# A change to a kernel

A Trainium2 kernel in raw Bass for eight cores. Each change is traced through the code before it is run; then its result is given, and at the end why.

## The kernel

This version passes the check below. Parts that the changes do not touch are left out, as marked.

~~~python
from contextlib import ExitStack
import numpy as np
import concourse.bass as bass
import concourse.mybir as mybir
from concourse.bass_utils import run_bass_kernel_spmd
from concourse.alu_op_type import AluOpType as ALU
F32 = mybir.dt.float32
BF16 = mybir.dt.bfloat16
I32 = mybir.dt.int32
AF = mybir.ActivationFunctionType
AX = mybir.AxisListType
D = 1024
T = 2048
DI = 2048
NH = 32
KC = 8
TILE = 512
# ... lines 18 to 30 left out
def phase_A(nc, main, G):
    ntiles = T // TILE
    NQ = 4
    NG = 6
    NS = 8
    NU = 50
    P = Scope(nc, main, "pA_")
    xr, sid, sidb = G["xr"], G["sid"], G["sidb"]
    def ext(name, shape):
        return nc.dram_tensor(name, shape, F32, kind="ExternalInput").ap()
    W = ext("A_W", [NU, 128, 1024])
    convT = ext("A_convT", [128, 64])
    cbT = ext("A_cbT", [128, 16])
    nscT = ext("A_nscT", [128, 8])
    alog = ext("A_alog", [NH, 1])
    dtbias = ext("A_dtbias", [NH, 1])
    late = ext("A_late", [128, TILE])
# ... lines 48 to 54 stand in the diff
    rstd = P.sb("rstd", [128, TILE], F32)
    rms = P.sb("rms", [128, TILE], F32)
    ptmp = [P.sb(f"ptmp{i}", [128, TILE], F32) for i in range(2)]
    sbm = [P.sb(f"sbm{i}", [128, TILE + 4], BF16) for i in range(4)]
    halo = P.sb("halo", [128, 64], BF16)
# ... lines 60 to 62 left out
    Xd = [P.sb(f"Xd{i}", [128, 16 * 192], BF16) for i in range(2)]
    X2 = P.sb("X2", [128, DI], BF16)
    eb = [P.sb(f"eb{i}", [128, TILE], F32) for i in range(2)]
    CE = [P.sb(f"CE{i}", [128, TILE], BF16) for i in range(4)]
    Rh = P.sb("Rh", [72, NH * 128], BF16)
# ... lines 68 to 70 left out
    ring = [P.sb(f"ring{i}", [128, 1024], BF16) for i in range(NS)]
    R0 = P.sb("R0", [NH, TILE], F32)
    R1 = P.sb("R1", [NH, TILE], F32)
    R2 = P.sb("R2", [NH, TILE], F32)
    R3 = P.sb("R3", [NH, TILE], F32)
# ... lines 76 to 78 left out
    msb = P.sb("msb", [128, 320], F32)
    BT = P.sb("BT", [128, 256], BF16)
    eLd = P.sb("eLd", [NH, 64], F32)
    slate = P.sb("slate", [128, TILE], BF16)
    spick = P.sb("spick", [NH, 16], F32)
    shalf = P.sb("shalf", [NH, 128], F32)
    ones32 = P.sb("ones32", [NH, 128], F32)
    zero32 = P.sb("zero32", [NH, 1], F32)
    scw = P.sb("scw", [128, 64], F32)
    scb = P.sb("scb", [128, 16], F32)
    snsc = P.sb("snsc", [128, 8], F32)
    salog = P.sb("salog", [NH, 1], F32)
    sdtb = P.sb("sdtb", [NH, 1], F32)
    negA = P.sb("negA", [NH, 1], F32)
    epsr = P.sb("epsr", [128, 1], F32)
    U = Scope(nc, main, "pAu_")
# ... lines 95 to 97 left out
    U = Scope(nc, main, "pAv_")
    xq = [U.sb(f"xq{i}", [128, TILE], BF16) for i in range(4)]
    t1 = [U.sb(f"t1_{i}", [128, TILE], F32) for i in range(2)]
    U.close()
    eps = G["eps"]
    onesD = G["onesD"]
    U = Scope(nc, main, "pAp_")
    bank = [U.ps(f"bank{i}", [128, 512], F32) for i in range(8)]
    U.close()
    U = Scope(nc, main, "pAq_")
    bankb = [U.ps(f"bankb{i}", [128, 1024], BF16) for i in range(8)]
# ... lines 109 to 117 stand in the diff
    def nth_E(m):
# ... lines 119 to 124 stand in the diff
            return S["p_pj"], 18 * i + u + 1
        if u < 34:
            return S["p_gt"], 16 * i + u - 17
        return S["p_o" if u % 2 else "p_w"], 8 * i + (u - 34) // 2 + 1
    def bcast(ap, shape, axis):
        return ap.unsqueeze(axis).broadcast_to(shape)
    def sp(e):
        xv = xr[:].rearrange("p (c t) -> p c t", c=KC)
        xi = G["x_in"].rearrange("(c p) t -> p c t", p=128)
        e.dma_start(xv[:, 0:4, 0:TILE], xi[:, 0:4, 0:TILE]).then_inc(S["d_x0"], 16)
        e.dma_start(xv[:, 4:8, 0:TILE], xi[:, 4:8, 0:TILE]).then_inc(S["d_x0b"], 16)
        for i in range(ntiles):
            for u in range(NU):
                n = NU * i + u
                if i == 0 and u in CASTS:
                    e.wait_ge(S["d_c%d" % CASTS.index(u)], 16)
                if u == 18:
                    e.wait_ge(S["v_dt"], 10 * i + 8)
# ... lines 143 to 146 left out
                    for l in range(2):
                        for q in range(NQ):
                            e.dma_start(Rh[64 + 2 * q + l:65 + 2 * q + l, :].rearrange("l (h t) -> l h t", h=NH),
                                        Lst[32 * l:32 * l + 32, q * 128:(q + 1) * 128]).then_inc(S["d_L"], 16)
                if u == 24 and i + 1 < ntiles:
                    e.dma_start(xv[:, :, (i + 1) * TILE:(i + 2) * TILE],
                                xi[:, :, (i + 1) * TILE:(i + 2) * TILE]).then_inc(S["d_x%d" % (i + 1)], 16)
                if n >= NS:
                    e.wait_ge(*unit_used(n - NS))
                e.dma_start(ring[n % NS][:], wt[u]).then_inc(S["d_w%d" % (n % NS)], 16)
    def norm_sums(e, i, j):
        n = 16 * i + j
        if n >= 4:
            e.wait_ge(S["p_st"], n - 3)
        e.activation(xq[n % 4][:], x_tile(i, j // 2), AF.Square if j % 2 else AF.Copy).then_inc(S["a_xq"], 1)
    def norm_scales(e, i):
        b = 6 * i
        e.wait_ge(S["p_st"], 16 * i + 15)
        if i > 0:
            e.wait_ge(S["g_res"], 24 * i)
            e.wait_ge(S["v_xn"], 16 * i)
        e.activation(mean[:], stat[0][:, 0:TILE], AF.Copy).then_inc(S["a_ln"], 1)
        e.wait_ge(S["a_ln"], b + 1)
        e.activation(rms[:], mean[:], AF.Square).then_inc(S["a_ln"], 1)
        e.wait_ge(S["v_ln"], 4 * i + 1)
        e.activation(rstd[:], var[:], AF.Ln, bias=eps[:, 0:1]).then_inc(S["a_ln"], 1)
        e.wait_ge(S["a_ln"], b + 3)
        e.activation(rstd[:], rstd[:], AF.Exp, scale=-0.5).then_inc(S["a_ln"], 1)
# ... lines 175 to 184 left out
    def gate_silu(e, i, j):
        n = 16 * i + j
        r = 21 + j if j < NG else j - NG
        e.wait_ge(S["p_gt"], n + 1)
        if n >= NG:
            e.wait_ge(S["v_yg"], n - NG + 1)
        e.activation(sg[n % NG][:], bank[r % 6][:, 0:TILE], AF.Silu).then_inc(S["a_gt"], 1)
# ... lines 192 to 213 left out
    def act(e):
# ... lines 215 to 230 left out
        for i in range(ntiles):
# ... lines 232 to 240 left out
            e.activation(R1[:], R1[:], AF.Exp, scale=-1.0).then_inc(S["a_dt"], 1)
            e.wait_ge(S["a_dt"], 7 * i + 3)
            e.activation(R1[:], R1[:], AF.Ln, bias=1.0).then_inc(S["a_dt"], 1)
            e.wait_ge(S["p_pj"], 18 * i + 2)
            if i > 0:
                e.wait_ge(S["g_CE"], 16 * i)
            e.activation(C2[:], bank[1][:, 0:TILE], AF.Copy).then_inc(S["a_pj"], 1)
            for c in range(16):
                n = 16 * i + c
                src = bank[(2 + c) % 6]
                e.wait_ge(S["p_pj"], 18 * i + 3 + c)
                if n >= 4:
                    e.wait_ge(S["v_cv"], 5 * (n - 3))
                e.activation(sbm[n % 4][:, 3:3 + TILE], src[:, 0:TILE], AF.Copy).then_inc(S["a_cx"], 1)
                if n >= 2:
                    e.wait_ge(S["a_cv"], n - 1)
                e.activation(cvt[n % 2][:], src[:, 0:TILE], AF.Identity, scale=scw[:, 4 * c + 3:4 * c + 4],
                             bias=scb[:, c:c + 1]).then_inc(S["a_pj"], 1)
                if c == 1:
                    e.wait_ge(S["v_dt"], 10 * i + 7)
                    if i > 0:
                        e.wait_ge(S["p_E"], 48 * i)
                        e.wait_ge(S["d_L"], 128 * i)
                    e.activation(Lst[0:32, :], R2[:], AF.Copy, scale=-1.0).then_inc(S["a_dt"], 1)
                    e.activation(R1[:], R2[:], AF.Exp).then_inc(S["a_dt"], 1)
                if c == 2:
                    e.wait_ge(S["v_dt"], 10 * i + 9)
                    e.activation(R3[:], R3[:], AF.Exp).then_inc(S["a_dt"], 1)
# ... lines 269 to 271 left out
            e.wait_ge(S["p_ms"], 2 * i + 1)
            if i > 0:
                e.wait_ge(S["p_sU"], 4 * i)
            e.activation(BT[:], bankb[2][:, 0:256], AF.Copy).then_inc(S["a_bt"], 1)
            for j in range(NG):
                gate_silu(e, i, j)
            for p in range(4):
                exp_L(e, i, p)
            for m in range(32):
# ... lines 281 to 284 left out
                if m >= 2 and m % 2 == 0 and m // 2 + 3 < 16:
                    exp_L(e, i, m // 2 + 3)
                if m >= 3 and m % 2 == 1:
                    y_out(e, i, (m - 3) // 2)
                if m % 8 == 5 and 4 * i + m // 8 < 4 * ntiles - 1:
# ... lines 290 to 301 stand in the diff
        b = 4 * i
        e.wait_ge(S["p_st"], 16 * i + 16)
        e.wait_ge(S["a_ln"], 6 * i + 2)
        e.tensor_tensor(var[:], stat[1][:, 0:TILE], rms[:], ALU.subtract).then_inc(S["v_ln"], 1)
        e.wait_ge(S["a_ln"], 6 * i + 4)
        e.tensor_tensor(rms[:], rstd[:], rstd[:], ALU.mult).then_inc(S["v_ln"], 1)
        e.wait_ge(S["v_ln"], b + 2)
        e.tensor_tensor(var[:], rms[:], var[:], ALU.mult).then_inc(S["v_ln"], 1)
        e.wait_ge(S["a_ln"], 6 * i + 6)
# ... lines 311 to 324 stand in the diff
        e.wait_ge(S["a_dt"], 7 * i + 2)
        e.tensor_scalar(R0[:], R0[:], sdtb[:, 0:1], 0.0, ALU.add, ALU.max).then_inc(S["v_dt"], 1)
        e.wait_ge(S["a_dt"], 7 * i + 4)
        e.wait_ge(S["v_dt"], b + 1)
        e.tensor_tensor(R0[:], R0[:], R1[:], ALU.add).then_inc(S["v_dt"], 1)
        e.wait_ge(S["v_dt"], b + 2)
        e.tensor_scalar(R1[:], R0[:], negA[:, 0:1], None, ALU.mult, ALU.bypass).then_inc(S["v_dt"], 1)
        e.wait_ge(S["v_dt"], b + 3)
        for q in range(NQ):
            e.tensor_tensor_scan(R2[:, q * 128:(q + 1) * 128], ones32[:], R1[:, q * 128:(q + 1) * 128],
                                 zero32[:, 0:1], ALU.mult, ALU.add).then_inc(S["v_dt"], 1)
    def dt_second(e, i):
        e.wait_ge(S["a_dt"], 7 * i + 5)
        e.wait_ge(S["v_dt"], 10 * i + 7)
        e.scalar_tensor_tensor(Lst[32:64, :], R2[:], -1.0, Lst[0:32, :], ALU.mult,
                               ALU.subtract).then_inc(S["v_dt"], 1)
        L4 = R2[:].rearrange("p (q t) -> p q t", q=NQ)
        e.tensor_tensor(R3[:].rearrange("p (q t) -> p q t", q=NQ), L4[:, :, 127:128].broadcast_to([NH, NQ, 128]),
                        L4, ALU.subtract).then_inc(S["v_dt"], 1)
        e.wait_ge(S["a_dt"], 7 * i + 6)
        e4 = R1[:].rearrange("p (q t) -> p q t", q=NQ)
        e.tensor_tensor(eLd[:].rearrange("p (q j) -> p q j", q=NQ), bcast(spick[:], [NH, NQ, 16], 1),
                        e4[:, :, 127:128].broadcast_to([NH, NQ, 16]), ALU.mult).then_inc(S["v_dt"], 1)
    def conv(e, i, c):
# ... lines 349 to 352 left out
        e.tensor_copy(src[:, 0:3], hal).then_inc(S["v_cv"], 1)
        e.wait_ge(S["a_cx"], n + 1)
        e.wait_ge(S["a_pj"], 18 * i + 3 + c)
        for k in range(3):
            e.wait_ge(S["v_cv"], b + 1 + k)
# ... lines 358 to 383 stand in the diff
        e.memset(epsr[:], 1e-6)
        e.memset(halo[:], 0.0)
        e.memset(state[:], 0.0)
        e.memset(Xd[0][:], 0.0)
# ... lines 388 to 396 stand in the diff
        for i in range(ntiles):
            dt_first(e, i)
            for c in range(16):
                conv(e, i, c)
                if c == 0:
                    dt_second(e, i)
            e.wait_ge(S["p_ms"], 2 * i + 1)
            if i > 0:
                e.wait_ge(S["g_dec"], 4 * i)
            e.tensor_copy(msb[:], bank[0][:, 0:320]).then_inc(S["v_ms"], 1)
# ... lines 407 to 413 stand in the diff
                e.wait_ge(S["a_E"], 48 * i + nth_E(m) + 1)
                if 32 * i + m >= 4:
                    e.wait_ge(S["p_y"], 32 * i + m - 3)
                e.tensor_tensor(Mb[m % 4][:].rearrange("p (h t) -> p h t", h=4),
                                Ef[m % 3][:].rearrange("p (h t) -> p h t", h=4),
                                bcast(Gm[:, q * 128:(q + 1) * 128], [128, 4, 128], 1),
                                ALU.mult).then_inc(S["v_M"], 1)
                if g == 2:
                    e.wait_ge(S["p_sU"], n + 1)
                    e.wait_ge(S["g_dec"], n + 1)
# ... lines 424 to 431 stand in the diff
                hj = hb[:, j * TILE:(j + 1) * TILE]
# ... lines 433 to 459 stand in the diff
                tmp = ptmp[c % 2]
                if c == 0:
                    e.wait_ge(S["a_ln"], 6 * i + 4)
                e.tensor_tensor(tmp[:], x_tile(i, c), mean[:], ALU.subtract).then_inc(S["g_res"], 1)
                e.wait_ge(S["g_res"], b + 1)
                e.tensor_tensor(tmp[:], tmp[:], rstd[:], ALU.mult).then_inc(S["g_res"], 1)
# ... lines 466 to 472 stand in the diff
                q = pc // 4
                n = 4 * i + q
                if pc % 4 == 2:
                    e.wait_ge(S["v_ms"], 2 * i + 1)
                    if n >= 1:
                        e.wait_ge(S["v_st"], 2 * n)
                        e.wait_ge(S["a_sb"], 2 * n)
# ... lines 480 to 490 stand in the diff
                e.tensor_tensor(CE[m % 4][:].rearrange("p (j t) -> p j t", j=4),
                                eb[m % 2][:].rearrange("p (j t) -> p j t", j=4),
                                bcast(C2[:, q * 128:(q + 1) * 128], [128, 4, 128], 1),
                                ALU.mult).then_inc(S["g_CE"], 1)
    def norm_pe(e, i, j):
        e.wait_ge(S["a_xq"], 16 * i + j + 1)
        e.matmul(stat[j % 2][:, 0:TILE], onesD[:], xq[(16 * i + j) % 4][:], start=(j < 2),
                 stop=(j >= 14)).then_inc(S["p_st"], 1)
    def project(e, i, u, dst):
        n = NU * i + u
        e.wait_ge(S["d_w%d" % (n % NS)], 16 * (n // NS + 1))
        for k in range(KC):
            op = e.matmul(dst[:, 0:TILE], ring[n % NS][:, k * 128:(k + 1) * 128], xn[:, k * TILE:(k + 1) * TILE],
# ... lines 504 to 508 left out
    def exponents(e, i, m):
# ... lines 510 to 512 left out
        e.matmul(bank[s % 2][:, 0:TILE], Lst[:, q * 128:(q + 1) * 128], Rh[:, g * 512:(g + 1) * 512],
                 start=True, stop=False)
        e.matmul(bank[s % 2][:, 0:TILE], sidb[:], slate[:], start=False, stop=True).then_inc(S["p_E"], 1)
    def rows_L(e, i, p):
# ... lines 517 to 519 left out
        for k in range(4):
            j = 4 * b + k
            op = e.matmul(bank[s % 2][:, k * 128:(k + 1) * 128], Rh[0:64, j * 256 + 64:j * 256 + 192],
                          Lst[0:64, q * 128:(q + 1) * 128], start=True, stop=True)
        op.then_inc(S["p_E"], 1)
    def transposes(e, i, q):
        for c in range(16):
            op = e.transpose(bankb[4 + c // 8][:, (c % 8) * 128:(c % 8 + 1) * 128],
                             hb[:, c * TILE + q * 128:c * TILE + (q + 1) * 128], sidb[:])
            if c % 8 == 7:
                op.then_inc(S["p_hT"], 1)
    def pe(e):
        id32 = sid[0:32, 0:32]
        e.wait_ge(S["v_ini"], 1)
        for j in range(16):
            norm_pe(e, 0, j)
        for i in range(ntiles):
            e.wait_ge(S["v_xn"], 16 * (i + 1))
            for u in range(18):
# ... lines 539 to 545 stand in the diff
            e.wait_ge(S["a_dt"], 7 * i + 7)
            for q in range(NQ):
                e.transpose(bank[0][:, q * 32:(q + 1) * 32], R0[:, q * 128:(q + 1) * 128], id32)
                e.transpose(bank[0][:, 128 + q * 32:160 + q * 32], R3[:, q * 128:(q + 1) * 128], id32)
            e.matmul(bank[0][:, 256:320], shalf[:], eLd[:], start=True, stop=True)
            for q in range(NQ):
                op = e.transpose(bankb[2][:, q * 64:(q + 1) * 64], Bq[:, q * 128:(q + 1) * 128], sidb[0:64, 0:64])
            op.then_inc(S["p_ms"], 1)
# ... lines 554 to 556 left out
            op.then_inc(S["p_ms"], 1)
            for j in range(NG):
                if j < 3:
                    e.wait_ge(S["a_pj"], 18 * i + 16 + j)
                elif j < 5:
                    e.wait_ge(S["v_ms"], 2 * i + j - 2)
                else:
                    e.wait_ge(S["a_bt"], i + 1)
                project(e, i, 18 + j, bank[(21 + j) % 6]).then_inc(S["p_gt"], 1)
            e.wait_ge(S["a_gt"], 16 * i + NG)
            e.wait_ge(S["a_cv"], 16 * (i + 1))
# ... lines 568 to 574 stand in the diff
            e.wait_ge(S["d_L"], 128 * (i + 1))
            for m in range(32):
                q, g = divmod(m, 8)
                n = 4 * i + q
                if m == 0:
# ... lines 580 to 589 stand in the diff
                    for b in range(2):
                        for half in range(2):
                            op = e.matmul(bank[6 + b][64 * half:64 * half + 64, 0:512], BT[:, q * 64:(q + 1) * 64],
                                          xv[:, 8 * b:8 * b + 8, half, :], start=True, stop=True)
                    op.then_inc(S["p_sU"], 1)
                    if n > 0:
                        e.wait_ge(S["a_sb"], 2 * n)
# ... lines 597 to 600 left out
                for k in range(2):
# ... lines 602 to 605 left out
                    e.matmul(dst, Xd[n % 2][:, j * 192:j * 192 + 128], M[:, 256 * k:256 * k + 128],
                             start=True, stop=False)
                    e.matmul(dst, Xd[n % 2][:, j * 192 + 64:j * 192 + 192], M[:, 256 * k + 128:256 * k + 256],
# ... lines 609 to 617 left out
                if g == 2 and q < 3:
                    e.wait_ge(S["v_X"], 2 * n + 2)
                    transposes(e, i, q + 1)
            for j in range(NG, 16):
# ... lines 622 to 624 left out
                elif r < 4:
                    e.wait_ge(S["a_y"], 16 * (i + 1))
                elif r < 6:
                    e.wait_ge(S["v_X"], 8 * (i + 1))
                else:
                    e.wait_ge(S["a_gt"], 16 * i + j - 5)
                project(e, i, 18 + j, bank[r % 6]).then_inc(S["p_gt"], 1)
                if i + 1 < ntiles and r < 8:
                    if r == 0:
                        e.wait_ge(S["v_st"], 8 * (i + 1))
                    norm_pe(e, i + 1, 2 * r)
                    norm_pe(e, i + 1, 2 * r + 1)
# ... lines 637 to 644 stand in the diff
                    for f in range(8):
# ... lines 646 to 652 stand in the diff
    return dict(sp=sp, act=act, dve=dve, pool=pool, pe=pe, end=[(S["v_o"], 8 * ntiles)])
def norm_tensors(P, G):
    return dict(onesD=G["onesD"], eps=G["eps"], xq=P.sb("xq", [128, 16 * TILE], BF16),
                m2=P.sb("m2", [128, TILE], F32), var=P.sb("var", [128, TILE], F32),
                rstd=P.sb("rstd", [128, TILE], F32), t1=[P.sb(f"t1_{i}", [128, TILE], F32) for i in range(2)])
def norm_cast(e, S, i, j, xr, L):
    if j == 0 and i > 0:
        e.wait_ge(S["p_st"], 2 * i)
    c = j // 2
    e.activation(L["xq"][:, j * TILE:(j + 1) * TILE], xr[:, c * T + i * TILE:c * T + (i + 1) * TILE],
                 AF.Square if j % 2 else AF.Copy).then_inc(S["a_xq"], 1)
def norm_pe(e, S, i, L):
    for half in range(2):
        if half == 0 and i > 0:
            e.wait_ge(S["v_xn"], 16 * i)
        for c in range(KC):
            e.wait_ge(S["a_xq"], 16 * i + 2 * c + half + 1)
# ... lines 670 to 672 left out
        op.then_inc(S["p_st"], 1)
def norm_act(e, S, i, L):
    e.wait_ge(S["p_st"], 2 * i + 1)
# ... lines 676 to 679 left out
    if i > 0:
        e.wait_ge(S["v_xn"], 16 * i)
# ... lines 682 to 684 left out
def norm_dve(e, S, i, xr, L, xn, free):
    e.wait_ge(S["p_st"], 2 * i + 2)
# ... lines 687 to 689 left out
    e.tensor_tensor(L["var"][:], L["stat"][1][:, 0:TILE], L["m2"][:], ALU.subtract).then_inc(S["v_var"], 1)
    for c in range(KC):
        xc = xr[:, c * T + i * TILE:c * T + (i + 1) * TILE]
        n = 16 * i + 2 * c
        e.tensor_tensor(L["t1"][c % 2][:], xc, L["stat"][0][:, 0:TILE], ALU.subtract).then_inc(S["v_xn"], 1)
# ... lines 695 to 698 left out
        e.wait_ge(S["v_xn"], n + 1)
        e.tensor_tensor(xn[:, c * TILE:(c + 1) * TILE], L["t1"][c % 2][:], L["rstd"][:],
                        ALU.mult).then_inc(S["v_xn"], 1)
def phase_B(nc, main, G, before):
    ntiles = T // TILE
    FF = 4096
    NFC = FF // 128
    NS = 8
    P = Scope(nc, main, "pB_")
    xr = G["xr"]
    W = nc.dram_tensor("B_W", [32, 128, 2048], F32, kind="ExternalInput").ap()
    b1T = nc.dram_tensor("B_b1T", [128, NFC], F32, kind="ExternalInput").ap()
    b2T = nc.dram_tensor("B_b2T", [128, KC], F32, kind="ExternalInput").ap()
    wt = nc.dram_tensor("B_wt_scr", [32, 128, 2048], BF16).ap()
    L = norm_tensors(P, G)
    xn = [P.sb(f"xn{i}", [128, KC * TILE], BF16) for i in range(2)]
    hb = P.sb("hb", [128, NFC * TILE], BF16)
    ring = [P.sb(f"ring{i}", [128, 2048], BF16) for i in range(NS)]
# ... lines 717 to 728 left out
    S = P.sems("d_ini d_s0 d_s1 d_s2 d_s3 d_t0 d_t1 d_w0 d_w1 d_w2 d_w3 d_w4 d_w5 d_w6 d_w7 "
               "v_ini v_rd v_sc p_sc g_lt v_tn a_xq p_st a_m2 v_var a_rs v_xn p_h a_h p_w p_o v_o")
# ... lines 731 to 779 left out
    def act(e):
# ... lines 781 to 786 left out
        for i in range(ntiles):
            for fc in range(NFC):
# ... lines 789 to 791 left out
                e.wait_ge(S["p_h"], n + 1)
# ... lines 793 to 796 left out
    def pool(e):
        for sem, v in before:
            e.wait_ge(sem, v)
        for m in range(64):
            if m == 0:
                e.wait_ge(S["v_sc"], 3)
            e.wait_ge(S["d_s%d" % (m % 4)], 16 * (16 + m // 4 + 1))
            if m >= 2:
# ... lines 805 to 810 stand in the diff
        e.memset(onesf[:], 1.0).then_inc(S["v_ini"], 1)
        for m in range(64):
            e.wait_ge(S["d_s%d" % (m % 4)], 16 * (m // 4 + 1))
            e.reduce_sum(acc[:, m:m + 1], ws[m % 4][:], axis=AX.X,
                         apply_absolute_value=True).then_inc(S["v_rd"], 1)
        e.wait_ge(S["v_rd"], 64)
        e.reduce_sum(tot[:], acc[:].rearrange("p (w m) -> p w m", w=2), axis=AX.X).then_inc(S["v_sc"], 1)
        norm_dve(e, S, 0, xr, L, xn[0], None)
        e.wait_ge(S["p_sc"], 1)
        e.tensor_scalar(thr[:], pkm[0][:, 0:2], 1.0 / (FF * D), 1e-8, ALU.mult, ALU.max).then_inc(S["v_sc"], 1)
        e.wait_ge(S["v_sc"], 2)
        e.tensor_scalar(nthr[:], thr[:], -0.5, None, ALU.mult, ALU.bypass).then_inc(S["v_sc"], 1)
        e.tensor_scalar(thr[:], thr[:], 0.5, None, ALU.mult, ALU.bypass).then_inc(S["v_sc"], 1)
        e.wait_ge(S["v_sc"], 4)
        for m in range(64):
# ... lines 826 to 829 left out
            e.scalar_tensor_tensor(wtt[m % 2][:], ws[m % 4][:], thr[:, m // 32:m // 32 + 1], wlt[m % 2][:],
                                   ALU.is_gt, ALU.subtract).then_inc(S["v_tn"], 1)
        e.wait_ge(S["d_ini"], 32)
        for i in range(ntiles):
            if i + 1 < ntiles:
                free = (S["p_h"], 32 * i) if i > 0 else None
                norm_dve(e, S, i + 1, xr, L, xn[(i + 1) % 2], free)
            for dm in range(KC):
                xc = xr[:, dm * T + i * TILE:dm * T + (i + 1) * TILE]
                e.wait_ge(S["p_o"], 8 * i + dm + 1)
                e.scalar_tensor_tensor(xc, pkm[(40 * i + 32 + dm) % 6][:, 0:TILE], sb2[:, dm:dm + 1], xc,
                                       ALU.add, ALU.add).then_inc(S["v_o"], 1)
    def pe(e):
# ... lines 843 to 845 left out
        e.wait_ge(S["v_ini"], 1)
# ... lines 847 to 849 left out
        for i in range(ntiles):
            e.wait_ge(S["v_xn"], 16 * (i + 1))
            for fc in range(NFC):
                n = 32 * i + fc // 2
                if fc % 2 == 0:
                    e.wait_ge(S["d_w%d" % (n % NS)], 16 * (n // NS + 1))
# ... lines 856 to 876 left out
    return dict(sp=sp, act=act, dve=dve, pool=pool, pe=pe, end=[(S["v_o"], 8 * ntiles)])
def phase_C(nc, main, G, before):
    ntiles = T // TILE
    P = Scope(nc, main, "pC_")
    xr, onesD, eps = G["xr"], G["onesD"], G["eps"]
    W = G["cws"]
    cast = G["S_cast"]
    bgT = nc.dram_tensor("C_bgT", [128, KC], F32, kind="ExternalInput").ap()
    xn = P.sb("xn", [128, KC * T], BF16)
# ... lines 886 to 890 left out
    mean = P.sb("mean", [128, TILE], F32)
    var = P.sb("var", [128, TILE], F32)
    rstd = P.sb("rstd", [128, TILE], F32)
    t1 = [P.sb(f"t1_{i}", [128, TILE], F32) for i in range(2)]
# ... lines 895 to 897 left out
    U = Scope(nc, main, "pCu_")
# ... lines 899 to 902 left out
    U = Scope(nc, main, "pCw_")
# ... lines 904 to 906 left out
    U = Scope(nc, main, "pCx_")
# ... lines 908 to 911 left out
    bank = [P.ps(f"bank{i}", [128, 512], F32) for i in range(8)]
    kvb, stat, rb = bank[0:3], bank[3:5], bank[5:8]
    S = P.sems("d_bg d_k0 d_k1 d_v0 d_v1 d_q d_g d_o v_ini a_xq p_st a_ln v_ln v_xn "
               "p_kv v_k1 a_k v_k a_v p_acc a_kv p_q v_q1 a_q v_q p_den v_den a_z p_g a_g v_zg p_num v_o2 p_w v_w")
    def x_tile(i, c):
        return xr[:, c * T + i * TILE:c * T + (i + 1) * TILE]
    def xs(i, k):
        return xn[:, k * T + i * TILE:k * T + (i + 1) * TILE]
    def half_of(w, h):
        return w[:, 4096 * h:4096 * h + 4096]
    def block(w, k, fc):
        o = (fc // 4) * 4096 + k * 512 + (fc % 4) * 128
        return w[:, o:o + 128]
    def sp(e):
# ... lines 926 to 940 stand in the diff
    def norm_sums(e, i, j):
        n = 16 * i + j
        if n >= 8:
            e.wait_ge(S["p_st"], n - 7)
        e.activation(xq[n % 8][:], x_tile(i, j // 2), AF.Square if j % 2 else AF.Copy).then_inc(S["a_xq"], 1)
    def norm_scales(e, i):
        e.wait_ge(S["p_st"], 16 * i + 16)
        if i > 0:
            e.wait_ge(S["v_xn"], 16 * i)
        e.activation(mean[:], stat[0][:, 0:TILE], AF.Copy).then_inc(S["a_ln"], 1)
        e.wait_ge(S["a_ln"], 4 * i + 1)
        e.activation(rstd[:], mean[:], AF.Square).then_inc(S["a_ln"], 1)
        e.wait_ge(S["v_ln"], i + 1)
        e.activation(rstd[:], var[:], AF.Ln, bias=eps[:, 0:1]).then_inc(S["a_ln"], 1)
        e.wait_ge(S["a_ln"], 4 * i + 3)
        e.activation(rstd[:], rstd[:], AF.Exp, scale=-0.5).then_inc(S["a_ln"], 1)
    def act(e):
# ... lines 958 to 962 left out
        e.wait_ge(S["v_ini"], 1)
        for i in range(ntiles):
            for tc in range(4):
# ... lines 966 to 972 left out
                for half in range(2):
                    n = 16 * i + 4 * tc + 2 + half
                    e.wait_ge(S["p_kv"], n + 1)
# ... lines 976 to 986 left out
        e.wait_ge(S["v_ini"], 2)
# ... lines 988 to 1047 left out
        e.tensor_tensor(var[:], stat[1][:, 0:TILE], rstd[:], ALU.subtract).then_inc(S["v_ln"], 1)
    def norm_chunk(e, i, c):
        n = 16 * i + 2 * c
        e.tensor_tensor(t1[c % 2][:], x_tile(i, c), mean[:], ALU.subtract).then_inc(S["v_xn"], 1)
        if c == 0:
            e.wait_ge(S["a_ln"], 4 * i + 4)
        e.wait_ge(S["v_xn"], n + 1)
        e.tensor_tensor(xs(i, c), t1[c % 2][:], rstd[:], ALU.mult).then_inc(S["v_xn"], 1)
# ... lines 1056 to 1070 left out
    def dve(e):
# ... lines 1072 to 1092 left out
        for i in range(ntiles):
# ... lines 1094 to 1103 left out
            for j in range(KC):
                m = 8 * i + j
                e.wait_ge(S["p_den"], m + 1)
                e.tensor_scalar(zs[:, j * TILE:(j + 1) * TILE], bank[order("den", j) % 8][:, 0:TILE], 8.0, 8e-6,
                                ALU.mult, ALU.max).then_inc(S["v_den"], 1)
            for j in range(KC):
# ... lines 1110 to 1113 left out
                e.tensor_tensor(z, z, gT[:, j * TILE:(j + 1) * TILE], ALU.mult).then_inc(S["v_zg"], 1)
                e.wait_ge(S["v_zg"], m + 1)
                e.wait_ge(S["p_num"], m + 1)
                e.tensor_tensor(qb[:, j * TILE:(j + 1) * TILE], bank[order("num", j) % 8][:, 0:TILE], z,
                                ALU.mult).then_inc(S["v_o2"], 1)
            for dm in range(KC):
                e.wait_ge(S["p_w"], 8 * i + dm + 1)
                e.tensor_tensor(x_tile(i, dm), x_tile(i, dm), bank[order("out", dm) % 8][:, 0:TILE],
                                ALU.add).then_inc(S["v_w"], 1)
    def q_out(e, i, fc):
        m = 8 * i + fc
        e.wait_ge(S["a_q"], m + 1)
        if i > 0 and fc == 0:
            e.wait_ge(S["p_w"], 8 * i)
        e.scalar_tensor_tensor(qb[:, fc * TILE:(fc + 1) * TILE], bank[order("q", fc) % 8][:, 0:TILE], 0.0,
                               et[m % 3][:], ALU.max, ALU.add).then_inc(S["v_q"], 1)
# ... lines 1130 to 1135 stand in the diff
            e.wait_ge(S["a_ln"], 4 * (i - 1) + 1)
        e.wait_ge(S["a_xq"], 16 * i + j + 1)
        e.matmul(stat[j % 2][:, 0:TILE], onesD[:], xq[(16 * i + j) % 8][:], start=(j < 2),
                 stop=(j >= 14)).then_inc(S["p_st"], 1)
    def kv_sums(e, i, tc):
# ... lines 1141 to 1148 left out
    def pe(e):
# ... lines 1150 to 1153 left out
        for i in range(ntiles):
            e.wait_ge(S["v_xn"], 16 * (i + 1))
            for tc in range(4):
                for s in range(4):
# ... lines 1158 to 1172 left out
                    op.then_inc(S["p_kv"], 1)
# ... lines 1174 to 1226 left out
def phase_D(nc, main, G, before):
    ntiles = T // TILE
    HID = 3072
    NFC = HID // 128
    NU, ND = 5, 3
    P = Scope(nc, main, "pD_")
    xr, x_out = G["xr"], G["x_out"]
    x_out_r = x_out.rearrange("(c p) t -> p c t", p=128)
    xr_r = xr[:].rearrange("p (c t) -> p c t", c=KC)
    wgus, wds, C = G["wgus"], G["wds"], G["S_cast"]
    L = norm_tensors(P, G)
    xn = [P.sb(f"xn{i}", [128, KC * TILE], BF16) for i in range(2)]
    hb = P.sb("hb", [128, NFC * TILE], BF16)
    gs = [P.sb(f"gs{i}", [128, TILE], BF16) for i in range(3)]
    wu = [P.sb(f"wu{i}", [128, 2048], BF16) for i in range(NU)]
# ... lines 1242 to 1244 left out
    S = P.sems("d_u0 d_u1 d_u2 d_u3 d_u4 d_d0 d_d1 d_d2 d_fin a_xq p_st a_m2 v_var a_rs v_xn "
               "p_g p_u a_g v_h p_o v_o")
# ... lines 1247 to 1249 left out
    def bank_free(e, n):
        if n >= 6:
            i, r = divmod(n - 6, 56)
            if r >= 48:
                e.wait_ge(S["v_o"], 8 * i + r - 48 + 1)
            elif r % 2 == 0:
                e.wait_ge(S["a_g"], 24 * i + r // 2 + 1)
            else:
                e.wait_ge(S["v_h"], 24 * i + r // 2 + 1)
# ... lines 1259 to 1268 stand in the diff
                if fc == 10 and i > 0:
                    e.wait_ge(S["v_o"], 8 * i)
                    e.dma_start(x_out_r[:, :, (i - 1) * TILE:i * TILE],
                                xr_r[:, :, (i - 1) * TILE:i * TILE]).then_inc(S["d_fin"], 16)
            if i == 0:
                e.wait_ge(C["d_cd"], 64)
            for dm in range(KC):
                n = 8 * i + dm
                if n >= ND:
                    e.wait_ge(S["p_o"], n - ND + 1)
                e.dma_start(wd[n % ND][:], wds[dm]).then_inc(S["d_d%d" % (n % ND)], 16)
        for dm in range(KC):
            e.wait_ge(S["v_o"], 8 * (ntiles - 1) + dm + 1)
            e.dma_start(x_out_r[:, dm, T - TILE:T], xr_r[:, dm, T - TILE:T]).then_inc(S["d_fin"], 16)
# ... lines 1283 to 1304 left out
    def dve(e):
# ... lines 1306 to 1308 left out
        for i in range(ntiles):
            for fc in range(NFC):
# ... lines 1311 to 1313 left out
                if fc == 0 and i > 0:
                    e.wait_ge(S["p_o"], 8 * i)
                e.tensor_tensor(hb[:, fc * TILE:(fc + 1) * TILE], gs[n % 3][:],
                                bank(56 * i + 2 * fc + 1)[:, 0:TILE], ALU.mult).then_inc(S["v_h"], 1)
# ... lines 1318 to 1320 left out
            for dm in range(KC):
                xc = xr[:, dm * T + i * TILE:dm * T + (i + 1) * TILE]
                e.wait_ge(S["p_o"], 8 * i + dm + 1)
                e.scalar_tensor_tensor(xc, bank(56 * i + 48 + dm)[:, 0:TILE], s2, xc,
                                       ALU.mult, ALU.add).then_inc(S["v_o"], 1)
    def pe(e):
# ... lines 1327 to 1329 left out
        for i in range(ntiles):
            e.wait_ge(S["v_xn"], 16 * (i + 1))
            for fc in range(NFC):
                n = 24 * i + fc
                e.wait_ge(S["d_u%d" % (n % NU)], 16 * (n // NU + 1))
                for half in range(2):
                    m = 56 * i + 2 * fc + half
                    bank_free(e, m)
                    for k in range(KC):
                        op = e.matmul(bank(m)[:, 0:TILE],
                                      wu[n % NU][:, half * 1024 + k * 128:half * 1024 + (k + 1) * 128],
                                      xn[i % 2][:, k * TILE:(k + 1) * TILE], start=(k == 0), stop=(k == KC - 1))
# ... lines 1342 to 1344 left out
            for dm in range(KC):
                n = 8 * i + dm
                m = 56 * i + 48 + dm
                e.wait_ge(S["d_d%d" % (n % ND)], 16 * (n // ND + 1))
                bank_free(e, m)
                for fc in range(NFC):
                    if dm == 0:
# ... lines 1352 to 1354 left out
                op.then_inc(S["p_o"], 1)
    P.close()
    return dict(sp=sp, act=act, dve=dve, pool=pool, pe=pe, end=[(S["v_o"], 8 * ntiles)])
def build_fused(phases=PHASES):
# ... lines 1359 to 1361 left out
    x_in = nc.dram_tensor("x_in", [D, T], F32, kind="ExternalInput").ap()
    identf = nc.dram_tensor("identf", [128, 128], F32, kind="ExternalInput").ap()
    x_out = nc.dram_tensor("x_out", [D, T], F32, kind="ExternalOutput").ap()
    xr = P.sb("xr", [128, KC * T], F32)
    sid = P.sb("sid", [128, 128], F32)
    sidb = P.sb("sidb", [128, 128], BF16)
    onesD = P.sb("onesD", [128, 128], BF16)
    eps = P.sb("eps", [128, 1], F32)
    S = P.sems("d_id v_init d_fin")
    wgu = nc.dram_tensor("D_wgu", [24, 128, 2048], I32, kind="ExternalInput").ap()
    wd = nc.dram_tensor("D_wd", [8, 128, 3072], I32, kind="ExternalInput").ap()
# ... lines 1373 to 1388 stand in the diff
        if name not in phases:
            continue
        part = make(nc, main, G) if name == "A" else make(nc, main, G, done)
        done = part["end"]
        parts.append(part)
    block = main.enter_context(nc.Block())
    @block.sync
    def _(e):
        e.dma_start(sid[:], identf).then_inc(S["d_id"], 16)
# ... lines 1398 to 1411 left out
    def _(e):
        e.wait_ge(S["d_id"], 16)
        e.tensor_copy(sidb[:], sid[:])
# ... lines 1415 to 1430 left out
def _units_A(w_in, w_out):
    pad = np.zeros((D, 32), np.float32)
    B, C = w_in[:, 4128:4192], w_in[:, 4192:4256]
# ... lines 1434 to 1449 left out
def _prep_inputs(inputs):
# ... lines 1451 to 1457 left out
    com = dict(
        A_W=_units_A(np.asarray(inputs["L0_attn_w_in"], f32), np.asarray(inputs["L0_attn_w_out"], f32)),
# ... lines 1460 to 1469 left out
        B_W=_units_B(np.asarray(inputs["L0_ffn_W1"], f32), np.asarray(inputs["L0_ffn_W2"], f32)),
# ... lines 1471 to 1491 left out
~~~

## The check

Each version is built for the chip and then run in the instruction-level simulator with its race detector on. The run must end, and the outputs must be finite and agree with the reference within bounds. A version can fail by a data race, a semaphore race, a deadlock, NaN or inf, wrong values, a read of memory that it has not written, or a refusal by the build. The simulator fills memory that was never written with NaN and refuses most reads of bytes that still belong to an earlier tile. The race detector takes semaphore waits and drains, with what follows from them, as order. Queue order serves between TensorE's matmuls and transposes, except in the row-tile case below; on another engine it does not order a compute instruction's write after an earlier compute instruction's read, whatever the distance. It also counts as data races, when nothing orders them, two engines on one PSUM bank and 32-partition quadrant, reads included; two matmuls from different row tiles of one tiling mode into one bank and quadrant; and two Pool instructions in which different Q7 cores both read or both write the same 16 partitions, the cores being counted from each operand's start partition. A wait on an engine's compute instruction covers its earlier compute instructions. Most reads of SBUF or PSUM bytes last written under another tensor's name are refused, padding included.

## Change 1, to the kernel above

~~~diff
--- before.py
+++ after.py
@@ -48,7 +48,7 @@
     lrow = ext("A_lrow", [8, TILE])
     pick = ext("A_pick", [NH, 16])
     halfs = ext("A_half", [NH, 128])
-    wt = nc.dram_tensor("A_wt_scr", [NU, 128, 1024], BF16).ap()
+    wt = nc.dram_tensor("A_wt_scr", [NU, 128, 1024 + 32], BF16).ap()[:, :, 0:1024]
     xn = P.sb("xn", [128, KC * TILE], BF16)
     mean = P.sb("mean", [128, TILE], F32)
     var = P.sb("var", [128, TILE], F32)
@@ -109,9 +109,10 @@
     U.close()
     stat = bank[6:8]
     S = P.sems("d_ini d_late d_x0 d_x0b d_x1 d_x2 d_x3 d_c0 d_c1 d_c2 d_c3 d_c4 d_c5 d_w0 d_w1 d_w2 d_w3 d_w4 d_w5 d_w6 d_w7 "
-               "d_L g_sel v_ini a_eA v_eA a_xq p_st a_ln v_ln v_xn g_res "
-               "p_pj a_pj a_cx v_cv a_cv a_dt v_dt p_ms v_ms a_bt p_gt a_gt p_hT v_X v_X2 g_X2 p_sU v_st a_sb g_dec "
+               "d_L v_sel v_ini a_eA v_eA a_xq p_st a_ln v_ln v_xn g_res "
+               "p_pj a_pj a_cx v_cv a_cv a_dt v_dt p_ms v_ms a_bt p_gt a_gt p_hT v_X v_X2 p_sU v_st a_sb g_dec "
                "p_E a_E v_M p_y a_y g_CE v_yg p_w p_o v_o")
+    G["ring"] = [S["d_w%d" % k] for k in range(NS)], 16 * NU * ntiles // NS
     def x_tile(i, c):
         return xr[:, c * T + i * TILE:c * T + (i + 1) * TILE]
     CASTS = (0, 2, 6, 10, 18, 34)
@@ -119,6 +120,8 @@
         return 4 + m + max(0, min((m - 1) // 2, 12))
     def nth_eL(p):
         return p if p < 4 else 7 + 3 * (p - 4)
+    def out_bank(dm):
+        return bank[(10 + dm) % 6] if dm < 6 else bank[dm]
     def unit_used(n):
         i, u = divmod(n, NU)
         if u < 18:
@@ -290,12 +293,12 @@
                     state_cast(e, i, m // 8)
             y_out(e, i, 15)
             for j in range(NG, 16):
-                gate_silu(e, i, j)
                 if i + 1 < ntiles and j < NG + 8:
                     if j == NG:
                         e.wait_ge(S["d_x%d" % (i + 1)], 16)
                     norm_sums(e, i + 1, 2 * (j - NG))
                     norm_sums(e, i + 1, 2 * (j - NG) + 1)
+                gate_silu(e, i, j)
             if i + 1 < ntiles:
                 norm_scales(e, i + 1)
     def norm_dve(e, i):
@@ -311,14 +314,19 @@
         e.tensor_tensor(rms[:], rstd[:], var[:], ALU.mult).then_inc(S["v_ln"], 1)
         if i > 0:
             e.wait_ge(S["p_gt"], 16 * i)
-        for c in range(KC):
-            n = 16 * i + 2 * c
-            e.tensor_tensor(t1[c % 2][:], x_tile(i, c), mean[:], ALU.subtract).then_inc(S["v_xn"], 1)
-            if c == 0:
-                e.wait_ge(S["v_ln"], b + 4)
-            e.wait_ge(S["v_xn"], n + 1)
-            e.scalar_tensor_tensor(xn[:, c * TILE:(c + 1) * TILE], t1[c % 2][:], snsc[:, c:c + 1], rms[:],
-                                   ALU.mult, ALU.mult).then_inc(S["v_xn"], 1)
+    def norm_chunk(e, i, c):
+        n = 16 * i + 2 * c
+        e.tensor_tensor(t1[c % 2][:], x_tile(i, c), mean[:], ALU.subtract).then_inc(S["v_xn"], 1)
+        if c == 0:
+            e.wait_ge(S["v_ln"], 4 * i + 4)
+        e.wait_ge(S["v_xn"], n + 1)
+        e.scalar_tensor_tensor(xn[:, c * TILE:(c + 1) * TILE], t1[c % 2][:], snsc[:, c:c + 1], rms[:],
+                               ALU.mult, ALU.mult).then_inc(S["v_xn"], 1)
+    def add_out(e, i, dm):
+        if dm == 0:
+            e.wait_ge(S["g_res"], 24 * (i + 1))
+        e.wait_ge(S["p_o"], 8 * i + dm + 1)
+        e.tensor_tensor(x_tile(i, dm), x_tile(i, dm), out_bank(dm)[:, 0:TILE], ALU.add).then_inc(S["v_o"], 1)
     def dt_first(e, i):
         b = 10 * i
         e.wait_ge(S["a_pj"], 18 * i + 1)
@@ -358,26 +366,26 @@
             e.scalar_tensor_tensor(cvt[n % 2][:], src[:, k:k + TILE], scw[:, 4 * c + k:4 * c + k + 1], cvt[n % 2][:],
                                    ALU.mult, ALU.add).then_inc(S["v_cv"], 1)
         e.tensor_copy(hal, src[:, TILE:TILE + 3]).then_inc(S["v_cv"], 1)
-    def x_out_of_psum(e, i, q):
+    def x_out_of_psum(e, i, q, hh):
         n = 4 * i + q
-        if n >= 2:
+        if hh == 0 and n >= 2:
             e.wait_ge(S["p_y"], 8 * (n - 1))
-        if n >= 1:
+        e.wait_ge(S["p_hT"], 2 * n + hh + 1)
+        xv = Xd[n % 2][:].rearrange("p (j k c) -> p j k c", j=16, k=3)
+        dt = msb[:, q * 32 + 16 * hh:q * 32 + 16 * hh + 16].rearrange("p (j f) -> p j f", f=2)
+        e.tensor_tensor(xv[:, 8 * hh:8 * hh + 8, 0:3:2, :],
+                        bankb[4 + hh][:].rearrange("p (j f c) -> p j f c", j=8, f=2),
+                        bcast(dt, [128, 8, 2, 64], 3), ALU.mult).then_inc(S["v_X"], 1)
+    def x_decayed(e, i, q, hh):
+        n = 4 * i + q
+        if hh == 0 and n >= 1:
             e.wait_ge(S["p_sU"], n)
+        e.wait_ge(S["v_X"], 2 * n + hh + 1)
         xv = Xd[n % 2][:].rearrange("p (j k c) -> p j k c", j=16, k=3)
-        for hh in range(2):
-            e.wait_ge(S["p_hT"], 2 * n + hh + 1)
-            dt = msb[:, q * 32 + 16 * hh:q * 32 + 16 * hh + 16].rearrange("p (j f) -> p j f", f=2)
-            e.tensor_tensor(xv[:, 8 * hh:8 * hh + 8, 0:3:2, :],
-                            bankb[4 + hh][:].rearrange("p (j f c) -> p j f c", j=8, f=2),
-                            bcast(dt, [128, 8, 2, 64], 3), ALU.mult).then_inc(S["v_X"], 1)
-        e.wait_ge(S["v_X"], 2 * n + 1)
-        x_decayed(e, q, 0, xv).then_inc(S["v_X2"], 1)
-    def x_decayed(e, q, hh, xv):
         ed = msb[:, 128 + q * 32 + 16 * hh:128 + q * 32 + 16 * hh + 16].rearrange("p (j f) -> p j f", f=2)
-        return e.tensor_tensor(X2[:, 1024 * hh:1024 * hh + 1024].rearrange("p (j f c) -> p j f c", j=8, f=2),
-                               xv[:, 8 * hh:8 * hh + 8, 0:3:2, :],
-                               bcast(ed, [128, 8, 2, 64], 3), ALU.mult)
+        e.tensor_tensor(X2[:, 1024 * hh:1024 * hh + 1024].rearrange("p (j f c) -> p j f c", j=8, f=2),
+                        xv[:, 8 * hh:8 * hh + 8, 0:3:2, :],
+                        bcast(ed, [128, 8, 2, 64], 3), ALU.mult).then_inc(S["v_X2"], 1)
     def dve(e):
         e.memset(ones32[:], 1.0)
         e.memset(zero32[:], 0.0)
@@ -388,9 +396,15 @@
         e.memset(Xd[1][:], 0.0)
         e.memset(stateb[0][:], 0.0)
         e.memset(stateb[1][:], 0.0).then_inc(S["v_ini"], 1)
+        for l in range(2):
+            r = slice(32 * l, 32 * l + 32)
+            e.tensor_copy(Rh[r, :].rearrange("k (h t) -> k h t", h=NH),
+                          bcast(sid[r, r], [32, NH, 128], 2)).then_inc(S["v_sel"], 1)
         e.wait_ge(S["d_ini"], 112)
         e.wait_ge(S["v_ini"], 1)
         norm_dve(e, 0)
+        for c in range(KC):
+            norm_chunk(e, 0, c)
         e.wait_ge(S["a_eA"], 1)
         e.tensor_scalar(negA[:], negA[:], -1.0, None, ALU.mult, ALU.bypass).then_inc(S["v_eA"], 1)
         e.wait_ge(S["v_eA"], 1)
@@ -407,7 +421,10 @@
             e.wait_ge(S["p_ms"], 2 * i + 2)
             e.tensor_copy(Gm[:], bank[1][:, 0:TILE]).then_inc(S["v_ms"], 1)
             e.wait_ge(S["v_ms"], 2 * i + 2)
-            x_out_of_psum(e, i, 0)
+            for hh in range(2):
+                x_out_of_psum(e, i, 0, hh)
+            for hh in range(2):
+                x_decayed(e, i, 0, hh)
             for m in range(32):
                 q, g = divmod(m, 8)
                 n = 4 * i + q
@@ -424,8 +441,10 @@
                     for b in range(2):
                         e.tensor_tensor(state[:, 512 * b:512 * b + 512], state[:, 512 * b:512 * b + 512],
                                         bank[6 + b][:, 0:512], ALU.add).then_inc(S["v_st"], 1)
-                if g == 4 and q < 3:
-                    x_out_of_psum(e, i, q + 1)
+                if g in (3, 4) and q < 3:
+                    x_out_of_psum(e, i, q + 1, g - 3)
+                if g in (5, 6) and q < 3:
+                    x_decayed(e, i, q + 1, g - 5)
             e.wait_ge(S["a_y"], 16 * (i + 1))
             for j in range(16):
                 e.wait_ge(S["a_gt"], 16 * i + j + 1)
@@ -433,27 +452,22 @@
                 e.tensor_tensor(hj, hj, sg[(16 * i + j) % NG][:], ALU.mult).then_inc(S["v_yg"], 1)
             if i + 1 < ntiles:
                 norm_dve(e, i + 1)
-            e.wait_ge(S["g_res"], 24 * (i + 1))
-            for dm in range(KC):
-                e.wait_ge(S["p_o"], 8 * i + dm + 1)
-                e.tensor_tensor(x_tile(i, dm), x_tile(i, dm), bank[(10 + dm) % 6][:, 0:TILE],
-                                ALU.add).then_inc(S["v_o"], 1)
+                for c in range(KC):
+                    norm_chunk(e, i + 1, c)
+                    if c >= 5:
+                        add_out(e, i, c - 5)
+            for dm in range(3 if i + 1 < ntiles else 0, KC):
+                add_out(e, i, dm)
     def pool(e):
-        ends = CASTS[1:] + (NU,)
+        ends = CASTS[1:]
         e.dma_start(wt[0:2], W[0:2]).then_inc(S["d_c0"], 16)
         e.wait_ge(S["d_x0b"], 16)
         e.dma_start(wt[2:6], W[2:6]).then_inc(S["d_c1"], 16)
         e.dma_start(wt[6:10], W[6:10]).then_inc(S["d_c2"], 16)
         e.dma_start(Lst[64:72, :], lrow).then_inc(S["d_late"], 16)
         e.dma_start(slate[:], late).then_inc(S["d_late"], 16)
-        for k in range(3, 6):
+        for k in range(3, 5):
             e.dma_start(wt[CASTS[k]:ends[k]], W[CASTS[k]:ends[k]]).then_inc(S["d_c%d" % k], 16)
-        e.wait_ge(G["d_id"], 16)
-        for l in range(2):
-            r = slice(32 * l, 32 * l + 32)
-            e.tensor_copy(Rh[r, :].rearrange("k (h t) -> k h t", h=NH),
-                          bcast(sid[r, r], [32, NH, 128], 2)).then_inc(S["g_sel"], 1)
-            e.wait_ge(S["g_sel"], l + 1)
         for i in range(ntiles):
             for c in range(KC):
                 b = 24 * i + 3 * c
@@ -466,7 +480,8 @@
                 e.wait_ge(S["g_res"], b + 2)
                 e.wait_ge(S["v_xn"], 16 * i + 2 * c + 1)
                 e.tensor_tensor(x_tile(i, c), x_tile(i, c), tmp[:], ALU.add).then_inc(S["g_res"], 1)
-            G["cast_CD"](e, i)
+            if i == 0:
+                e.dma_start(wt[34:50], W[34:50]).then_inc(S["d_c5"], 16)
             e.wait_ge(S["a_pj"], 18 * i + 2)
             for pc in range(16):
                 m = 16 * i + pc
@@ -480,11 +495,6 @@
                     sv = state[:].rearrange("p (j c) -> p j c", j=16)
                     e.tensor_tensor(sv, sv, bcast(msb[:, 256 + 16 * q:272 + 16 * q], [128, 16, 64], 2),
                                     ALU.mult).then_inc(S["g_dec"], 1)
-                    e.wait_ge(S["v_X"], 2 * n + 2)
-                    if n >= 1:
-                        e.wait_ge(S["p_sU"], n)
-                    xv = Xd[n % 2][:].rearrange("p (j k c) -> p j k c", j=16, k=3)
-                    x_decayed(e, q, 1, xv).then_inc(S["g_X2"], 1)
                 e.wait_ge(S["a_E"], 48 * i + nth_eL(pc) + 1)
                 if m >= 4:
                     e.wait_ge(S["p_y"], 2 * m - 6)
@@ -539,7 +549,7 @@
                 if u >= 6:
                     e.wait_ge(S["a_pj"], 18 * i + u - 5)
                 elif i > 0:
-                    e.wait_ge(S["v_o"], 8 * i - 5 + u)
+                    e.wait_ge(S["v_o"], 8 * (i - 1) + (u + 2) % 6 + 1)
                 project(e, i, u, bank[u % 6]).then_inc(S["p_pj"], 1)
             e.wait_ge(S["a_pj"], 18 * i + 15)
             e.wait_ge(S["v_dt"], 10 * i + 10)
@@ -568,7 +578,7 @@
             transposes(e, i, 0)
             e.wait_ge(S["v_dt"], 10 * i + 8)
             if i == 0:
-                e.wait_ge(S["g_sel"], 2)
+                e.wait_ge(S["v_sel"], 2)
                 e.wait_ge(S["d_late"], 32)
             for p in range(4):
                 rows_L(e, i, p)
@@ -580,10 +590,11 @@
                     exponents(e, i, 0)
                     exponents(e, i, 1)
                 if g == 0:
-                    e.wait_ge(S["v_X2"], n + 1)
-                    e.wait_ge(S["g_X2"], n + 1)
+                    e.wait_ge(S["v_X2"], 2 * n + 2)
                     if q == 0:
                         e.wait_ge(S["v_ln"], 4 * i + 1)
+                        if i > 0:
+                            e.wait_ge(S["v_o"], 8 * i)
                     else:
                         e.wait_ge(S["v_st"], 2 * n)
                     xv = X2[:].rearrange("p (j f c) -> p j f c", j=16, f=2)
@@ -637,8 +648,11 @@
             for dm in range(KC):
                 if dm < 6:
                     e.wait_ge(S["a_gt"], 16 * i + 11 + dm)
+                elif i + 1 < ntiles:
+                    e.wait_ge(S["v_ln"], 4 * (i + 1) + 1)
+                    e.wait_ge(S["a_ln"], 6 * (i + 1) + 1)
                 else:
-                    e.wait_ge(S["v_o"], 8 * i + dm - 5)
+                    e.wait_ge(S["v_st"], 8 * (i + 1))
                 for half in range(2):
                     n = NU * i + 34 + 2 * dm + half
                     e.wait_ge(S["d_w%d" % (n % NS)], 16 * (n // NS + 1))
@@ -646,7 +660,7 @@
                         j = 8 * half + f
                         if dm == 0:
                             e.wait_ge(S["v_yg"], 16 * i + j + 1)
-                        op = e.matmul(bank[(10 + dm) % 6][:, 0:TILE], ring[n % NS][:, f * 128:(f + 1) * 128],
+                        op = e.matmul(out_bank(dm)[:, 0:TILE], ring[n % NS][:, f * 128:(f + 1) * 128],
                                       hb[:, j * TILE:(j + 1) * TILE], start=(j == 0), stop=(j == 15))
                     op.then_inc(S["p_w" if half == 0 else "p_o"], 1)
     P.close()
@@ -805,6 +819,10 @@
                 e.wait_ge(S["v_tn"], m - 1)
             e.tensor_scalar(wlt[m % 2][:], ws[m % 4][:], nthr[:, m // 32:m // 32 + 1], None, ALU.is_lt,
                             ALU.bypass).then_inc(S["g_lt"], 1)
+        for i, ws_i in enumerate(((0,), (1,), (2, 3), (4,))):
+            e.wait_ge(S["p_h"], 32 * i + 8)
+            for w in ws_i:
+                G["cast_C"](e, w)
     def dve(e):
         for sem, v in before:
             e.wait_ge(sem, v)
@@ -926,15 +944,19 @@
         for sem, v in before:
             e.wait_ge(sem, v)
         e.dma_start(sbg[:], bgT).then_inc(S["d_bg"], 16)
-        e.wait_ge(cast["d_cc"], 80)
+        e.wait_ge(cast["d_cc"], 16)
         e.dma_start(half_of(Wk, 0), W[0, 0]).then_inc(S["d_k0"], 16)
         e.dma_start(half_of(Wk, 1), W[0, 1]).then_inc(S["d_k1"], 16)
+        e.wait_ge(cast["d_cc"], 32)
         e.dma_start(half_of(Wv, 0), W[1, 0]).then_inc(S["d_v0"], 16)
         e.dma_start(half_of(Wv, 1), W[1, 1]).then_inc(S["d_v1"], 16)
+        e.wait_ge(cast["d_cc"], 48)
         for h in range(2):
             e.dma_start(half_of(Wq, h), W[2, h]).then_inc(S["d_q"], 16)
+        e.wait_ge(cast["d_cc"], 64)
         for h in range(2):
             e.dma_start(half_of(Wg, h), W[3, h]).then_inc(S["d_g"], 16)
+        e.wait_ge(cast["d_cc"], 80)
         e.wait_ge(S["p_kv"], 16 * ntiles)
         for h in range(2):
             e.dma_start(half_of(Wv, h), W[4, h]).then_inc(S["d_o"], 16)
@@ -1130,6 +1152,9 @@
     def pool(e):
         for sem, v in before:
             e.wait_ge(sem, v)
+        for i in range(4):
+            e.wait_ge(S["p_kv"], 12 + 16 * i)
+            G["cast_D"](e, i)
     def norm_pe(e, i, j):
         if j == 0 and i > 0:
             e.wait_ge(S["v_ln"], i)
@@ -1259,10 +1284,11 @@
     def sp(e):
         for sem, v in before:
             e.wait_ge(sem, v)
-        e.wait_ge(C["d_cgu"], 64)
         for i in range(ntiles):
             for fc in range(NFC):
                 n = 24 * i + fc
+                if i == 0 and fc % 6 == 0:
+                    e.wait_ge(C["d_cgu"], 16 * (fc // 6 + 1))
                 if n >= NU:
                     e.wait_ge(S["p_u"], n - NU + 1)
                 e.dma_start(wu[n % NU][:], wgus[fc]).then_inc(S["d_u%d" % (n % NU)], 16)
@@ -1373,16 +1399,20 @@
     wgus = nc.dram_tensor("D_wgu_scr", [24, 128, 2048], BF16).ap()
     wds = nc.dram_tensor("D_wd_scr", [8, 128, 3072], BF16).ap()
     cw = nc.dram_tensor("C_W", [5, 2, 128, 4096], F32, kind="ExternalInput").ap()
-    cws = nc.dram_tensor("C_W_scr", [5, 2, 128, 4096], BF16).ap()
+    cws = nc.dram_tensor("C_W_scr", [5, 2, 128, 4096 + 64], BF16).ap()[:, :, :, 0:4096]
     S_cast = P.sems("d_cgu d_cd d_cc")
     G = dict(xr=xr, sid=sid, sidb=sidb, onesD=onesD, eps=eps,
              x_in=x_in, d_id=S["d_id"], x_out=x_out, wgus=wgus, wds=wds, cws=cws, S_cast=S_cast)
-    def cast_CD(e, i):
-        for w in ((0,), (1,), (2,), (3, 4))[i]:
-            e.dma_start(cws[w], cw[w]).then_inc(S_cast["d_cc"], 16)
+    def cast_C(e, w):
+        if w > 0:
+            e.wait_ge(S_cast["d_cc"], 16 * w)
+        e.dma_start(cws[w], cw[w]).then_inc(S_cast["d_cc"], 16)
+    def cast_D(e, i):
+        if i > 0:
+            e.wait_ge(S_cast["d_cgu"], 16 * i)
         e.dma_start(wgus[6 * i:6 * i + 6], wgu[6 * i:6 * i + 6]).then_inc(S_cast["d_cgu"], 16)
         e.dma_start(wds[2 * i:2 * i + 2], wd[2 * i:2 * i + 2]).then_inc(S_cast["d_cd"], 16)
-    G["cast_CD"] = cast_CD
+    G["cast_C"], G["cast_D"] = cast_C, cast_D
     done = [(S["v_init"], 1)]
     parts = []
     for name, make in (("A", phase_A), ("B", phase_B), ("C", phase_C), ("D", phase_D)):
~~~

### Trace

1. Hunks in order:
 - `wt` gets a row pitch of 1056, sliced to 1024.
 - `g_sel` becomes `v_sel`, `g_X2` goes, `G["ring"]` is stored.
 - `out_bank` puts dm 6 and 7 in banks 6 and 7.
 - ACT issues `norm_sums` before `gate_silu`.
 - The norm loop becomes `norm_chunk`; `add_out` is new and interleaved.
 - `x_out_of_psum` and `x_decayed` split by hh, all on DVE; counts on `v_X2` double.
 - DVE writes the Rh selector rows instead of Pool.
 - Pool loses those copies, half of X2 and `cast_CD`; `wt[34:50]` is cast after tile 0's residuals.
 - PE waits change: `v_o` for u<6, `v_sel`, `v_X2`, `v_o` before sU, new waits for dm 6 and 7.
 - Phase B's Pool casts C weights, phase C's Pool casts D weights; the SP waits are split.
 - `cws` is padded.

2. Padded scratch. `wt[0:2]` writes columns 0:1024 and SP reads `wt[u]`, the same columns; `cws` likewise with 4096 of 4160. No reader touches the pad. Rows are contiguous runs of 2 KiB and 8 KiB. `wt[34:50]` has 16*128 = 2048 destination rows. The casts stay on GpSimd, which the Trainium skill's DMA page requires for a cast. `G["ring"]` has the value 16*50*4/8 = 400 and no printed user.

3. Cast chunks. `ends = CASTS[1:]` is (2,6,10,18,34); k = 3, 4 give 10:18 and 18:34. Unit 34 on comes from the `i == 0` DMA on `d_c5`, and SP waits for `d_c5` at u = 34 of tile 0. Pool reaches it after eight residual chunks, which need `v_xn` up to 15 and the norm scales. None needs a unit of 34 or later, so no cycle.

4. Rh on DVE. Who orders `sid`'s load before `bcast(sid[r, r], ...)`? Phase A's `dve` prints no `d_id` wait. The fused block has a body with `e.wait_ge(S["d_id"], 16)` and `e.tensor_copy(sidb[:], sid[:])`; its decorator is left out. Old Pool code carried its own `d_id` wait, and `tensor_copy` there fits the vector body, which would run ahead of phase A's part. The printed lines do not show it outright, so a small risk stays. The shapes are [32,32,128] on partitions 0–31 and 32–63, one quadrant each. PE waits `v_sel` 2 before `rows_L`, and SP's DMA writes only rows 64–71.

5. ACT swap. Can PE and ACT lock? For j = 6, ACT issues sums 0 and 1 of tile i+1, then the silu waits `p_gt` 16i+7, which PE gives before norm_pe 0. For j = 8, sums 4 and 5 wait `p_st` n-3, meaning norm_pe 0 and 1, after project j = 6. At j = 13, sums 14 and 15 need norm_pe 10 and 11, after project 11, which needs `a_gt` only for j = 5 (16i+11-5 = 16i+6). All lies behind ACT, so this closes.

6. norm_chunk. t1 reuse on DVE needs more than queue order: chunk c overwrites what chunk c-2's second op read. Chunk c-1's `e.wait_ge(S["v_xn"], n + 1)`, with n = 16i+2(c-1), covers that op's increment. xn is overwritten after `p_gt` 16(i+1), past the last projection of tile i. Rows of x for tile i+1 are ordered through ACT's `d_x` wait and `a_ln`.

7. add_out. With i = 0: chunks 0–5, add 0, chunk 6, add 1, chunk 7, add 2, then adds 3–7. Add 0 waits `g_res` 24, Pool's last write to tile 0. `p_o` dm+1 comes from PE, whose output work for dm 0–2 needs `v_yg` (issued earlier on DVE) and `a_gt`. So chunk 7 cannot be starved.

8. Banks 6 and 7 for dm 6, 7. They hold the next tile's statistics. Readers: ACT's mean from `stat[0]` (`a_ln` 6(i+1)+1) and DVE's variance from `stat[1]` (`v_ln` 4(i+1)+1). PE waits for both before the matmul; both come from `norm_scales` and the start of `norm_dve`, ahead of every add_out. Later printed norm lines use mean, rms, var, rstd only. On the last tile PE waits `v_st` 32, two per step over 16 steps. Next use is sU at q = 0, behind the new `e.wait_ge(S["v_o"], 8 * i)`; DVE reaches 8i before `dt_first(i)`. No bank collision remains.

9. Banks 0–5 in the next tile. Bank u was last used by dm with (10+dm)%6 = u, so dm = (u+2)%6: u = 0 gives dm 2, wait 8(i-1)+3; u = 3 gives dm 5, wait +6; u = 4 gives dm 0, wait +1. Correct.

10. Split X path. For q+1, x_out runs at g = 3 and 4, decay at g = 5 and 6. At g = 3 DVE waits `p_hT` 2(n+1)+1, from transposes that PE issues at the end of g = 2. PE there needs M for m = 8q+2, which DVE gave at g = 2. DVE's state add at g = 2 needs `g_dec` n+1 from Pool at pc = 4q+2; Pool waits `v_st` 2n and `a_sb` 2n, both from the previous step. Pool no longer waits `v_X`, which only loosens it.

11. PE at the next g = 0 waits `v_X2` 2n+2. For n = 1, that is 4: two before the loop, two at g = 5 and 6 of q = 0. DVE gets to g = 6 with exponents PE has already issued, at least for m = 6, and `p_y` for m-3. No cycle.

12. Overwrites. Xd[n%2] is rewritten after `p_y` 8(n-1) at hh = 0, which precedes hh = 1 in the queue. The older DVE read by x_decayed(n-2) needs a wait too: PE took `v_X2` 2(n-2)+2 before those y matmuls, so `p_y` implies it. X2 is rewritten after `p_sU` n, the sU of n-1. `v_X` 2n+hh+1 orders x_out before the decay's read, as the skill's VectorE page demands of a same-engine read after write. `v_X2` implies `v_X`, so PE's Xd reads keep their order without `g_X2`. msb's next write waits `p_ms`, which PE issues after `v_X2` of the last step.

13. Weight casts. `cast_C` waits `d_cc` 16w before DMA w, so partial counts cannot mix; the SP thresholds 16, 32, 48, 64, 80 each name one DMA. `cast_D` waits `d_cgu` 16i; phase D waits 16, 32, 48, 64 at fc 0, 6, 12, 18, matching `wgus[6i:6i+6]`. `d_cd` is awaited only at its total, 64. Triggers: `p_h` 8, 40, 72, 104 of 128 and `p_kv` 12, 28, 44, 60 of 64, all reached. Every w of 0–4 is covered by ((0,),(1,),(2,3),(4,)).

14. Weighing. No fault was found. The riskiest new access is the output accumulation in banks 6 and 7, closed by `e.wait_ge(S["a_ln"], 6 * (i + 1) + 1)` with the `v_ln` wait above it, and on reuse by `e.wait_ge(S["v_o"], 8 * i)`. What remains is DVE's `sid` read, which rests on left-out lines. The forecast is a pass.

Verdict before the run: it passes the check (chance of passing: 87 in 100).

### Result

The version passed the check. It also gave the right result on a Trainium2 chip.

## Why change 1 passed

A near version failed with a semaphore race:

~~~text
SemaphoreRace: SP (I-1187) waits for semaphore $105 d_cc >= 32, which can be met by Pool (I-8653) (incremented it to 16), Pool (I-8655) (incremented it to 32) and also by Pool (I-8658) (incremented it to 64), Pool (I-8660) (incremented it to 80): on hardware the wait may pass after either.
~~~

From that version to this one (the hunks that bear on the fault; one other is left out):

~~~diff
--- before.py
+++ after.py
@@ -944,14 +945,17 @@
             e.wait_ge(sem, v)
         e.dma_start(sbg[:], bgT).then_inc(S["d_bg"], 16)
-        e.wait_ge(cast["d_cc"], 32)
+        e.wait_ge(cast["d_cc"], 16)
         e.dma_start(half_of(Wk, 0), W[0, 0]).then_inc(S["d_k0"], 16)
         e.dma_start(half_of(Wk, 1), W[0, 1]).then_inc(S["d_k1"], 16)
+        e.wait_ge(cast["d_cc"], 32)
         e.dma_start(half_of(Wv, 0), W[1, 0]).then_inc(S["d_v0"], 16)
         e.dma_start(half_of(Wv, 1), W[1, 1]).then_inc(S["d_v1"], 16)
-        e.wait_ge(cast["d_cc"], 80)
+        e.wait_ge(cast["d_cc"], 48)
         for h in range(2):
             e.dma_start(half_of(Wq, h), W[2, h]).then_inc(S["d_q"], 16)
+        e.wait_ge(cast["d_cc"], 64)
         for h in range(2):
             e.dma_start(half_of(Wg, h), W[3, h]).then_inc(S["d_g"], 16)
+        e.wait_ge(cast["d_cc"], 80)
         e.wait_ge(S["p_kv"], 16 * ntiles)
         for h in range(2):
@@ -1401,6 +1405,10 @@
              x_in=x_in, d_id=S["d_id"], x_out=x_out, wgus=wgus, wds=wds, cws=cws, S_cast=S_cast)
     def cast_C(e, w):
+        if w > 0:
+            e.wait_ge(S_cast["d_cc"], 16 * w)
         e.dma_start(cws[w], cw[w]).then_inc(S_cast["d_cc"], 16)
     def cast_D(e, i):
+        if i > 0:
+            e.wait_ge(S_cast["d_cgu"], 16 * i)
         e.dma_start(wgus[6 * i:6 * i + 6], wgu[6 * i:6 * i + 6]).then_inc(S_cast["d_cgu"], 16)
         e.dma_start(wds[2 * i:2 * i + 2], wd[2 * i:2 * i + 2]).then_inc(S_cast["d_cd"], 16)
~~~

The risky place is the weight hand-over from Pool to SP through `d_cc`. SP now reads `W[0]` after 16, `W[1]` after 32, and so on, while five casting DMAs add 16 each to one semaphore. The DMA page gives the rule: completion is not ordered between DMAs, so two in flight on one semaphore can fill each other's count. `e.wait_ge(S["p_h"], 32 * i + 8)` spaces the issues but waits for no cast.

What holds is `e.wait_ge(S_cast["d_cc"], 16 * w)` before each cast but the first: when cast w starts, all earlier ones have landed, so 16, 32, 48, 64 and 80 each have one meaning.

The near version lacked that wait. Its message says SP's `d_cc >= 32` can be met by I-8653 and I-8655 and also by I-8658 (to 64) and I-8660 (to 80). It had thresholds 32 and 80, so finer thresholds alone would not have helped. The like chain on `d_cgu` guards phase D's partial waits; no message names that semaphore, so its absence alone is not run. `d_cd` needs none: it is awaited only at its total of 64.

The pre-change kernel waited for the totals, 80 and 64.

The trace in hindsight. Step 13 decided it: "waits `d_cc` 16w before DMA w, so partial counts cannot mix". Its figures recount correctly, p_h 8, 40, 72, 104 of 128 and p_kv 12, 28, 44, 60 of 64 included.

Step 5 is false where project 11 "needs `a_gt` only for j = 5 (16i+11-5 = 16i+6)". With r = j - NG = 5, the printed branch `elif r < 6` waits for `v_X` at 8*(i+1); the `a_gt` branch begins at r = 6, j = 12. DVE gives that `v_X` during its loop over m, so the closing of step 5 stands. The assignment of r on PE is left out.

Step 4 rested on a left-out decorator; the passing run settles that `sid` read.

To carry over. When a wait for the total of several DMAs on one semaphore is split into partial thresholds, check that each DMA which a partial wait does not count is issued after a wait for the full count of those it does count, or is ordered after that partial wait itself; a wait on compute progress between the issues does not do this unless that progress itself follows one of these waits.
